# A change to a kernel

A Trainium2 kernel in raw Bass. Each change is traced through the code before it is run; then its result is given, and at the end why.

## The inputs

From the reference program:

~~~python
kernel_name = 'mk_gnn_ffn_d4_gnn_r32_7aec33'
~~~

The reference program's inputs, by name, type and shape:

~~~text
x: float32 [3125, 256]
src: int32 [53125]
dst: int32 [53125]
edge_attr_3: float32 [53125, 3]
edge_weight: float32 [53125]
L0_gnn_W_neigh: float32 [256, 256]
L0_gnn_W_self: float32 [256, 256]
L0_gnn_b_self: float32 [256]
L0_ffn_attention_mask: float32 [8, 1, 1, 128]
L0_ffn_wr: float32 [256, 1]
L0_ffn_br: float32 [1]
L0_ffn_w1: float32 [256, 1024]
L0_ffn_b1: float32 [1024]
L0_ffn_w2: float32 [1024, 256]
L0_ffn_b2: float32 [256]
L1_gnn_W: float32 [256, 256]
L1_gnn_a_src: float32 [8, 32]
L1_gnn_a_dst: float32 [8, 32]
L1_gnn_edge_W: float32 [256, 3]
L1_gnn_edge_b: float32 [256]
L1_gnn_bias: float32 [256]
L1_ffn_gate_w: float32 [256, 8]
L1_ffn_gate_b: float32 [8]
L1_ffn_w1: float32 [8, 256, 1024]
L1_ffn_b1: float32 [8, 1024]
L1_ffn_w2: float32 [8, 1024, 256]
L1_ffn_b2: float32 [8, 256]
L2_gnn_weight_l: float32 [256, 256]
L2_gnn_bias_l: float32 [256]
L2_gnn_weight_r: float32 [256, 256]
L2_gnn_bias_r: float32 [256]
L2_ffn_gamma: float32 [256]
L2_ffn_beta: float32 [256]
L2_ffn_Wr: float32 [256, 8]
L2_ffn_br: float32 [8]
L2_ffn_W1: float32 [8, 256, 512]
L2_ffn_b1: float32 [8, 512]
L2_ffn_W2: float32 [8, 512, 256]
L2_ffn_b2: float32 [8, 256]
L3_gnn_W1: float32 [256, 128]
L3_gnn_b1: float32 [128]
L3_gnn_W2: float32 [128, 256]
L3_gnn_b2: float32 [256]
L3_ffn_W1: float32 [256, 1024]
L3_ffn_b1: float32 [1024]
L3_ffn_Wg: float32 [1024, 8]
L3_ffn_bg: float32 [8]
L3_ffn_Wd: float32 [8, 1024, 256]
L3_ffn_bd: float32 [8, 256]
~~~

## The kernel

This version passes the check below. Parts that the changes do not touch are left out, as marked.

~~~python
import concourse.bass as bass
from concourse import mybir
from concourse.bass import ds
from contextlib import ExitStack
F32, I32, U32 = mybir.dt.float32, mybir.dt.int32, mybir.dt.uint32
ALU, ACT, AX = mybir.AluOpType, mybir.ActivationFunctionType, mybir.AxisListType
P = 128
NODES, D = 3125, 256
EDGES = 53125
NT = 26
ROWS = NT * P
FULL = NODES // P
# ... lines 13 to 20 left out
LANES = 4
BF16 = mybir.dt.bfloat16
ST = 25
SRC = ST * P
BANKS = 7
REGS = 32
CELLS = BANKS * 512
TC = ET // 4
WT = CELLS // P
class Core:
    pass
def tensors(nc, g, stack):
    def sb(name, shape, dt=F32):
        return stack.enter_context(nc.sbuf_tensor(g.tag + name, shape, dt))
# ... lines 35 to 54 left out
    g.counts = nc.dram_tensor("edge_counts", (SRC * CELLS, 1), BF16).ap()
    g.counts_in = [nc.alloc_semaphore(f"counts_in{k}") for k in range(LANES)]
    g.share_cell, g.shares = sb("share_cell", [P, ET], I32), sb("shares", [P, ET])
    g.weights = nc.dram_tensor("edge_weights", (CELLS * SRC, 1), F32).ap()
    g.weights_in = [nc.alloc_semaphore(f"weights_in{k}") for k in range(LANES)]
# ... lines 60 to 62 left out
        sem = lambda n: nc.alloc_semaphore(g.tag + n)
# ... lines 64 to 72 left out
        block = stack.enter_context(nc.Block(g.tag + "load_graph"))
        @block.sync
        def _(sp):
            sp.dma_start(g.dstc[:, :], a.dst_cols).then_inc(idx_loaded, 16)
            sp.dma_start(g.srcc[:, 0:ET], a.src_cols).then_inc(idx_loaded, 16)
            sp.wait_ge(x_cleared, 1)
            for lo, hi, piece in zip(g.x_cuts, g.x_cuts[1:], g.x_in):
                sp.dma_start(g.x[:, lo:hi, :], a.x[lo * P:hi * P, :].rearrange("(t p) d -> p t d", p=P)).then_inc(piece, 16)
            sp.dma_start(g.x[0:REST, FULL, :], a.x[FULL * P:NODES, :]).then_inc(g.x_in[-1], 16)
        @block.gpsimd
        def _(pool):
            nc.gpsimd.memset(g.ident[:, :], 0.0).then_inc(ident0, 1)
            nc.gpsimd.iota(g.iota[:, :], [[1, 2 * P]], base=0, channel_multiplier=0,
                           allow_small_or_imprecise_dtypes=True).then_inc(consts, 1)
            nc.gpsimd.iota(g.node_id[:, :], [[P, NT]], base=0, channel_multiplier=1,
                           allow_small_or_imprecise_dtypes=True).then_inc(consts, 1)
            pool.wait_ge(ident0, 1)
            nc.gpsimd.affine_select(out=g.ident[:, :], in_=g.ident[:, :], compare_op=ALU.not_equal, fill=1.0,
                                    base=0, pattern=[[-1, P]], channel_multiplier=1).then_inc(consts, 1)
# ... lines 92 to 110 left out
        def _(pe):
            pe.wait_ge(win, 2)
            pe.wait_ge(consts, 7)
            nc.tensor.matmul(g.ps[0][:, 0:ET], g.ones[0:1, :], first[0:1, :, :].rearrange("o p k -> o (p k)"), start=True, stop=True).then_inc(win_sum, 1)
def landed(eng, lanes, t):
    eng.wait_ge(lanes[t % LANES], 16 * (t // LANES + 1))
def place_counts(nc, g, pool, lo, hi):
    for t in range(lo, hi):
        if t >= LANES:
            landed(pool, g.counts_in, t - LANES)
        nc.gpsimd.indirect_dma_start(g.counts, bass.IndirectOffsetOnAxis(ap=g.cell[:, t:t + 1].bitcast(U32), axis=0),
                                     g.repeats[:, t:t + 1], None).then_inc(g.counts_in[t % LANES], 16)
def place_weights(nc, g, pool, lo, hi):
    for t in range(lo, hi):
        if t >= LANES:
            landed(pool, g.weights_in, t - LANES)
        nc.gpsimd.indirect_dma_start(g.weights, bass.IndirectOffsetOnAxis(ap=g.share_cell[:, t:t + 1].bitcast(U32), axis=0),
                                     g.shares[:, t:t + 1], None).then_inc(g.weights_in[t % LANES], 16)
# ... lines 129 to 134 left out
        sem = lambda n: nc.alloc_semaphore(g.tag + n)
        stat, aggr, root, inv, shifted, normed, scaled, stored = (sem("ln_" + n) for n in ("stat", "aggr", "root", "inv", "shifted", "normed", "scaled", "stored"))
        shift = stack.enter_context(nc.sbuf_tensor(g.tag + "ln_shift", [P, NT], F32))
        block = stack.enter_context(nc.Block(g.tag + "layer_norm"))
# ... lines 139 to 179 left out
        def _(sp):
            if meanwhile is not None:
                meanwhile(sp)
            by_tile = table.rearrange("(t p) d -> p t d", p=P)
            pieces = ((0, 6), (6, LN_FIRST), (LN_FIRST, 21), (21, NT))
            for lo, hi in pieces:
                sp.wait_ge(scaled, min(hi, BY_ACT))
                if hi > BY_ACT:
                    sp.wait_ge(normed, hi - BY_ACT)
                sp.dma_start(by_tile[:, lo:hi, :], g.xn[:, lo:hi, :]).then_inc(stored, 16)
            sp.wait_ge(stored, 16 * len(pieces))
# ... lines 191 to 206 left out
def turn_sums(nc, g, name, chunks, den_t=None, den=None):
    with ExitStack() as stack:
        turned, back = nc.alloc_semaphore(g.tag + name + "_turned"), [nc.alloc_semaphore(g.tag + name + f"_back{k}") for k in range(2)]
        block = stack.enter_context(nc.Block(g.tag + name + "_turn_sums"))
        W, acc = chunks * P, g.acc[:, :, :].rearrange("p t d -> p (t d)")
        @block.tensor
        def _(pe):
            for t in range(NT):
                if t >= 4:
                    pe.wait_ge(back[t % 2], (t - 4) // 2 + 1)
                for c in range(chunks):
                    last = nc.tensor.transpose(g.ps[t % 4][:, c * P:(c + 1) * P], g.acct[:, c, t * P:(t + 1) * P], g.ident[:, :])
                if den is not None:
                    last = nc.tensor.transpose(g.ps[t % 4][:, W:W + HEADS], den_t[:, t * P:(t + 1) * P], g.ident[0:HEADS, 0:HEADS])
                last.then_inc(turned, 1)
        @block.vector
        def _(dve):
            for t in range(0, NT, 2):
                dve.wait_ge(turned, t + 1)
                last = nc.vector.tensor_copy(acc[:, t * W:(t + 1) * W], g.ps[t % 4][:, 0:W])
                if den is not None:
                    last = nc.vector.tensor_copy(den[:, t, :], g.ps[t % 4][:, W:W + HEADS])
                last.then_inc(back[0], 1)
            dve.wait_ge(back[0], NT // 2)
        @block.scalar
        def _(act):
            for t in range(1, NT, 2):
                act.wait_ge(turned, t + 1)
                last = nc.scalar.activation(acc[:, t * W:(t + 1) * W], g.ps[t % 4][:, 0:W], ACT.Copy)
                if den is not None:
                    last = nc.scalar.activation(den[:, t, :], g.ps[t % 4][:, W:W + HEADS], ACT.Copy)
                last.then_inc(back[1], 1)
            act.wait_ge(back[1], NT // 2)
# ... lines 240 to 242 left out
        sem = lambda n: nc.alloc_semaphore(g.tag + name + n)
        staged = [sem(f"_staged{k}") for k in range(K)]
        turned, lhs_ready, product, used = sem("_turned"), sem("_lhs_ready"), sem("_product"), sem("_used")
        rows = stack.enter_context(nc.sbuf_tensor(g.tag + name + "_rows", [P, 2, K, chunks * P], F32))
        lhs = stack.enter_context(nc.sbuf_tensor(g.tag + name + "_lhs", [P, 2, K * chunks * P], F32))
        block = stack.enter_context(nc.Block(g.tag + name))
# ... lines 249 to 254 left out
        def _(sp):
            if meanwhile is not None:
                meanwhile(sp)
        @block.gpsimd
        def _(pool):
            if any(who == "pool" for who, f in stage):
                with nc.gpsimd.Fori(0, NT // 2) as i:
                    for s in range(2):
                        staging(pool, "pool", 2 * i + s, s)
# ... lines 264 to 296 left out
        def _(act):
            act.sem_inc(lhs_ready, 2)
            with nc.scalar.Fori(0, NT // 2) as i:
                for s in range(2):
                    t = 2 * i + s
                    staging(act, "act", t, s)
                    act.wait_ge(turned, t + 3)
                    act.wait_ge(product, t + 1)
                    nc.scalar.activation(lhs[:, s, :], g.ps[s][:, 0:K * chunks * P], ACT.Copy).then_inc(lhs_ready, 1)
# ... lines 306 to 321 left out
def load_weights(nc, g, name, pairs):
    with ExitStack() as stack:
        loaded = nc.alloc_semaphore(g.tag + name + "_loaded")
        block = stack.enter_context(nc.Block(g.tag + name + "_load"))
        @block.sync
        def _(sp):
            for dst, src in pairs:
                sp.dma_start(dst, src).then_inc(loaded, 16)
            sp.wait_ge(loaded, 16 * len(pairs))
def loads(nc, g, name, pairs):
    loaded = nc.alloc_semaphore(g.tag + name + "_loaded")
# ... lines 333 to 349 left out
        sb = lambda n, s: stack.enter_context(nc.sbuf_tensor(g.tag + n, s, F32))
# ... lines 351 to 358 left out
def layer0_sums(nc, g, a, table, w_self, b_self, inv):
    key_bytes = nc.dram_tensor("key_bytes", (3, ET * P), BF16).ap()
    with ExitStack() as stack:
        sem = lambda n: nc.alloc_semaphore(g.tag + "sum_" + n)
        sb = lambda n, s, d=F32: stack.enter_context(nc.sbuf_tensor(g.tag + "sum_" + n, s, d))
        gathered = [sem(f"gathered{u}") for u in range(U)]
        key_in = [sem(f"key_in{k}") for k in range(2)]
        zeroed, weights_in, shared = sem("weights_zeroed"), sem("weights_in"), sem("shared")
        cleared, negated, far, hot, summed, added, rows_in_, row_key, stored, step, numbered, last_seen, lined, spread, ones_cast = (sem(n) for n in (
            "cleared", "negated", "far", "hot", "tile_summed", "tile_added", "rows_in", "row_key", "stored", "step", "numbered", "last_seen", "lined", "spread", "ones_cast"))
        matched, counted, turned, lifted, product, used, done = (sem(n) for n in (
            "matched", "counted", "turned", "lifted", "product", "used", "done"))
# ... lines 371 to 382 left out
        block = stack.enter_context(nc.Block(g.tag + "sum_edges"))
# ... lines 384 to 386 left out
        def _(sp):
# ... lines 388 to 397 left out
            for c in range(NG0):
# ... lines 399 to 405 left out
                if c == 0:
                    sp.wait_ge(cleared, 2)
                sp.dma_start(*clears[c]).then_inc(zeroed, 16)
            for to, of in clears[NG0:]:
                sp.dma_start(to, of).then_inc(zeroed, 16)
            sp.wait_ge(zeroed, 16 * len(clears))
        @block.gpsimd
        def _(pool):
            nc.gpsimd.iota(own[:, :], [[1, ET]], base=NODES, channel_multiplier=0, allow_small_or_imprecise_dtypes=True).then_inc(numbered, 1)
            for t in range(ET):
                if t >= U:
                    pool.wait_ge(summed, (t - U) // 2 + 1)
                nc.gpsimd.indirect_dma_start(rows[:, t % U, :], None, table,
                                             bass.IndirectOffsetOnAxis(ap=g.srcc[:, t:t + 1].bitcast(U32), axis=0)).then_inc(gathered[t % U], 16)
        @block.tensor
        def _(pe):
# ... lines 422 to 456 left out
            for t in range(ET):
# ... lines 458 to 468 left out
                pe.wait_ge(hot, p + 1)
                if p >= 4:
                    pe.wait_ge(added, p - 3)
# ... lines 472 to 476 left out
                last.then_inc(summed, 1)
            count(NG0 - 1)
        @block.scalar
        def _(act):
            def far_from(p):
                if p >= 2:
                    act.wait_ge(hot, p - 1)
# ... lines 484 to 486 left out
                last.then_inc(far, 1)
            act.wait_ge(negated, 1)
            far_from(0)
            for t in range(ET):
                if t % 2 == 0:
# ... lines 492 to 494 left out
                    if p >= 4:
                        act.wait_ge(summed, p - 3)
                    act.wait_ge(far, p + 1)
                    nc.scalar.activation(onehot[:, p % 4, :], dist[:, p % 2, :], ACT.Relu, bias=g.ones[:, 0:1], scale=-1.0).then_inc(hot, 1)
# ... lines 499 to 503 left out
        def _(dve):
            base = [nc.vector.alloc_register(g.tag + f"sum_base{u}") for u in range(REGS)]
            nc.vector.tensor_scalar(minus_local[:, :], g.local[:, 0:ET], -1.0, None, ALU.mult).then_inc(negated, 1)
# ... lines 507 to 522 left out
            nc.vector.memset(zeros[:, :], 0.0).then_inc(cleared, 1)
            nc.vector.memset(g.acct[:, :, :], 0.0).then_inc(cleared, 1)
# ... lines 525 to 540 left out
            nc.vector.scalar_tensor_tensor(out=low_cell[:, :], in0=srcf[:, :], scalar=float(CELLS), in1=own[:, :], op0=ALU.mult, op1=ALU.add).then_inc(step, 1)
# ... lines 542 to 556 left out
            dve.wait_ge(cleared, 2)
# ... lines 558 to 579 left out
            for t in range(ET):
# ... lines 581 to 595 left out
                dve.wait_ge(summed, p + 1)
                if p:
                    dve.wait_ge(added, p)
                nc.vector.tensor_tensor(g.acct[:, :, ds(b, 2 * P)], g.acct[:, :, ds(b, 2 * P)], sums(p), ALU.add).then_inc(added, 1)
# ... lines 600 to 607 left out
def layer0_neighbours(nc, g, w_neigh, inv):
    with ExitStack() as stack:
        product, added = nc.alloc_semaphore(g.tag + "nb_product"), nc.alloc_semaphore(g.tag + "nb_added")
        block = stack.enter_context(nc.Block(g.tag + "neighbours"))
        @block.tensor
        def _(pe):
            for t in range(NT):
                if t >= 8:
                    pe.wait_ge(added, t - 7)
                for c in range(2):
                    last = nc.tensor.matmul(g.ps[t % 8][:, 0:D], g.acct[:, c, t * P:(t + 1) * P], w_neigh[:, c, :], start=(c == 0), stop=(c == 1))
                last.then_inc(product, 1)
        @block.vector
        def _(dve):
            for t in range(NT):
                dve.wait_ge(product, t + 1)
                nc.vector.scalar_tensor_tensor(out=g.x[:, t, :], in0=g.ps[t % 8][:, 0:D], scalar=inv[:, t:t + 1], in1=g.x[:, t, :],
                                               op0=ALU.mult, op1=ALU.add).then_inc(added, 1)
            dve.wait_ge(added, NT)
class NormTurn:
    def __init__(self, nc, g, name, stack, xnt):
        self.nc, self.g, self.xnt = nc, g, xnt
        self.stat, self.aggr, self.root, self.inv, self.shifted, self.by_act, self.by_dve, self.turned, self.placed = (nc.alloc_semaphore(g.tag + name + n) for n in (
# ... lines 631 to 692 left out
def layer0_ffn(nc, g, a, table):
    scratch = nc.dram_tensor("score_scratch", (ROWS,), F32).ap()
    with ExitStack() as stack:
        sb = lambda n, s: stack.enter_context(nc.sbuf_tensor(g.tag + n, s, F32))
# ... lines 697 to 703 left out
        with ExitStack() as s2:
            sem = lambda n: nc.alloc_semaphore(g.tag + "mod_" + n)
            ranked, selected, hidden, active, summed, used, passed, biased, gated = (sem(n) for n in
                ("ranked", "selected", "hidden", "active", "summed", "used", "passed", "biased", "gated"))
            above, ahead, same = (s2.enter_context(nc.sbuf_tensor(g.tag + n, [P, NT], F32)) for n in ("above", "ahead", "same"))
            junk = s2.enter_context(nc.sbuf_tensor(g.tag + "rank_junk", [P, 3, ROWS], F32))
            before = s2.enter_context(nc.sbuf_tensor(g.tag + "before", [P, P], F32))
# ... lines 711 to 716 left out
            def _(pool):
                nc.gpsimd.affine_select(out=before[:, :], in_=g.ones[:, :], compare_op=ALU.is_gt, fill=0.0, base=0,
                                        pattern=[[-1, P]], channel_multiplier=1).then_inc(passed, 1)
                place_weights(nc, g, pool, 0, PLACED[0])
                for t in range(0, NT):
                    front.normed(pool, t)
                    nc.gpsimd.tensor_tensor(g.x[:, t, :], g.x[:, t, :], g.xn[:, t, :], ALU.add).then_inc(passed, 1)
                place_weights_beside(nc, g, pool, PLACED[0], PLACED[1], hidden, 5, NF * (ROWS // G))
            @block.sync
            def _(sp):
                for dst, src in weights:
                    sp.dma_start(dst, src).then_inc(loaded, 16)
                sp.wait_ge(copied, 1)
                sp.dma_start(scratch.rearrange("(t p) -> t p", p=P), score_rows[:, :]).then_inc(stored, 16)
                sp.wait_ge(stored, 16)
                sp.dma_start(srow[:, :], across(scratch)).then_inc(across_in, 16)
            @block.tensor
            def _(pe):
                pe.sem_inc(hidden, 4)
                for i in range(0, ROWS // G):
# ... lines 737 to 753 left out
                    for s in range(-(-w // P)):
# ... lines 755 to 760 left out
                        last.then_inc(summed, 1)
            @block.scalar
            def _(act):
                front.scalar(act)
                act.sem_inc(active, 4)
                act.sem_inc(summed, 2)
                act.sem_inc(used, 2)
                for i in range(0, ROWS // G):
                    w = min(G, NODES - i * G)
                    for f in range(NF):
                        act.wait_ge(hidden, NF * i + f + 5)
                        if f == 0:
                            act.wait_ge(summed, 2 * i + 2)
                        nc.scalar.activation(ht[:, f, 0:w], g.ps[f % 4][:, 0:w], ACT.Gelu_apprx_tanh,
                                             bias=b1[:, f:f + 1]).then_inc(active, 1)
                    for s in range(-(-w // P)):
                        act.wait_ge(summed, 2 * i + s + 3)
                        nc.scalar.activation(g.acc[:, ds(2 * i + s, 1), :], g.ps[4 + s][:, 0:D], ACT.Copy).then_inc(used, 1)
            @block.vector
            def _(dve):
# ... lines 781 to 826 left out
                def add_bias(t):
                    dve.wait_ge(used, t + 3)
                    nc.vector.tensor_tensor(g.acc[:, t, :], g.acc[:, t, :], b2[:, :], ALU.add).then_inc(biased, 1)
                add_bias(0)
                for t in range(ST):
                    if t + 1 < ST:
                        add_bias(t + 1)
                    dve.wait_ge(biased, t + 1)
# ... lines 835 to 848 left out
        sb = lambda n, s, d=F32: stack.enter_context(nc.sbuf_tensor(g.tag + n, s, d))
# ... lines 850 to 858 left out
        sb = lambda n, s, d=F32: stack.enter_context(nc.sbuf_tensor(g.tag + n, s, d))
# ... lines 860 to 1029 left out
def edge_scores(nc, g, hs, a, attr_parts, w_rows, htable, kept, alpha, dst_chunks, ids):
    with ExitStack() as stack:
        sem = lambda n: nc.alloc_semaphore(g.tag + "s_" + n)
# ... lines 1033 to 1035 left out
        hot, looked, encoded, relued, based, mixed, reduced, totalled, leaked = (sem(n) for n in (
            "hot", "looked_up", "encoded", "relued", "based", "mixed", "reduced", "totalled", "leaked"))
        sb = lambda n, s, d=F32: stack.enter_context(nc.sbuf_tensor(g.tag + "s_" + n, s, d))
# ... lines 1039 to 1044 left out
        block = stack.enter_context(nc.Block(g.tag + "edge_scores"))
        hflat = hs[:, :, :].rearrange("p t d -> p (t d)")
        @block.gpsimd
        def _(pool):
            for t in range(ET):
                if t >= U and t % Q == 0:
                    pool.wait_ge(put[t // Q % PARTS], 16 * (t // U))
                nc.gpsimd.indirect_dma_start(rows[:, t % U, :], None, htable,
                                             bass.IndirectOffsetOnAxis(ap=g.srcc[:, t:t + 1].bitcast(U32), axis=0)).then_inc(gathered[t % U], 16)
# ... lines 1054 to 1079 left out
        def _(pe):
            window = [nc.tensor.alloc_register(g.tag + f"pe_window{u}") for u in range(REGS)]
            for t in range(ET):
# ... lines 1083 to 1091 left out
                pe.wait_ge(hot, t + 1)
# ... lines 1093 to 1099 left out
        def _(act):
            for t in range(ET):
                act.wait_ge(encoded, t + 1)
                if t >= 4:
                    act.wait_ge(mixed, t - 3)
                nc.scalar.activation(enc[:, t % 4, :], g.ps[t % 4][:, 0:D], ACT.Relu).then_inc(relued, 1)
        @block.vector
        def _(dve):
            nc.vector.memset(edge_attr[:, :, :], 1.0).then_inc(ones_set, 1)
            def build(t):
# ... lines 1110 to 1113 left out
                nc.vector.tensor_tensor(onehot_t[:, t % 4, :, :], dst[:, t // Q % PARTS, t % Q * P:(t % Q + 1) * P].unsqueeze(1).to_broadcast([P, 2, P]),
                                        ids[:, t, :].unsqueeze(2).to_broadcast([P, 2, P]), ALU.is_equal).then_inc(hot, 1)
# ... lines 1116 to 1157 left out
def edge_softmax(nc, g, alpha, dst):
    BIG = 1e30
    by_chunk = alpha[:, :, :].rearrange("p (c i) h -> p i c h", c=CH)
    with ExitStack() as stack:
        sem = lambda n: nc.alloc_semaphore(g.tag + "m_" + n)
        sb = lambda n, s, d=F32: stack.enter_context(nc.sbuf_tensor(g.tag + n, s, d))
        turned, placed, step, diff, ends, wide, expd, shared, back, home, breaks, barred, scanned, opened = (sem(n) for n in (
            "turned", "placed", "step", "diff", "ends", "wide", "exp", "shared", "back", "home", "breaks", "barred", "scanned", "opened"))
        ordered = ordered_scores(g)
        score, fwd, bwd = sb("score_t", [P, CE]), sb("fwd", [P, CE]), sb("bwd", [P, CE])
        fresh, fresh_b = g.acct[:, 0, :], g.acct[:, 1, :]
        edge, row = sb("chunk_edge", [P, 4]), sb("chunk_edge_row", [1, 4 * P])
# ... lines 1170 to 1181 stand in the diff
        def _(pe):
            for k, (q, m) in enumerate(groups):
                if k >= 4:
                    pe.wait_ge(placed, k - 3)
                for i in range(m):
                    last = nc.tensor.transpose(g.ps[k % 4][:, i * P:(i + 1) * P], ordered[:, q + i, :], g.ident[:, :])
                last.then_inc(turned, 1)
            pe.wait_ge(ends, 1)
            for r in range(4):
                last = nc.tensor.transpose(g.ps[4][0:1, r * P:(r + 1) * P], edge[:, r:r + 1], g.ident[:, :])
# ... lines 1192 to 1285 left out
            nc.vector.tensor_scalar(fwd[:, :], cur, edge[:, 3:4], carry[:, 0:1], ALU.is_equal, ALU.mult)
            done(nc.vector.tensor_scalar(fresh[:, :], cur, edge[:, 2:3], carry[:, 1:2], ALU.is_equal, ALU.mult))
            done(nc.vector.scalar_tensor_tensor(out=bwd[:, :], in0=bwd[:, :], scalar=1e-10, in1=fwd[:, :], op0=ALU.max, op1=ALU.add))
            done(nc.vector.tensor_tensor(bwd[:, :], bwd[:, :], fresh[:, :], ALU.add))
            for k, (q, m) in enumerate(groups):
                cols = slice(q * P, (q + m) * P)
                done(nc.vector.reciprocal(bwd[:, cols], bwd[:, cols]))
                nc.vector.tensor_tensor(score[:, cols], score[:, cols], bwd[:, cols], ALU.mult).then_inc(shared, 1)
RG = 6
def weighted_sum(nc, g, kept, weight, bias):
    with ExitStack() as stack:
# ... lines 1297 to 1309 stand in the diff
            for k in range(ET // Q):
# ... lines 1311 to 1325 stand in the diff
        @block.tensor
        def _(pe):
            for p in range(PAIRS):
                pe.wait_ge(hot, p + 1)
                if p >= 4:
                    pe.wait_ge(added, p - 3)
                pe.wait_ge(weighed, p + 1)
                for c in range(2):
                    nc.tensor.matmul(sums(p)[:, c, :], part[:, p % 4, 1, c * P:(c + 1) * P], onehot[:, p % 4, P:3 * P], start=True, stop=False)
                    last = nc.tensor.matmul(sums(p)[:, c, 0:P], part[:, p % 4, 0, c * P:(c + 1) * P], onehot[:, p % 4, 0:P], start=False, stop=True)
                last.then_inc(summed, 1)
            pe.wait_ge(added, PAIRS)
            for t in range(ST):
                if t >= 4:
                    pe.wait_ge(raised, t - 3)
# ... lines 1341 to 1344 left out
        def _(act):
            def far_from(p):
                if p >= 2:
                    act.wait_ge(hot, p - 1)
# ... lines 1349 to 1351 left out
                last.then_inc(far, 1)
            act.wait_ge(negated, 1)
            far_from(0)
            for p in range(PAIRS):
                if p + 1 < PAIRS:
                    far_from(p + 1)
                if p >= 4:
                    act.wait_ge(summed, p - 3)
                act.wait_ge(far, p + 1)
                nc.scalar.activation(onehot[:, p % 4, :], dist[:, p % 2, :], ACT.Relu, bias=g.ones[:, 0:1], scale=-1.0).then_inc(hot, 1)
        @block.vector
        def _(dve):
            base = [nc.vector.alloc_register(g.tag + f"base{u}") for u in range(REGS)]
            nc.vector.tensor_scalar(minus_local[:, :], g.local[:, 0:ET], -1.0, None, ALU.mult).then_inc(negated, 1)
            nc.vector.memset(g.acct[:, :, :], 0.0).then_inc(cleared, 1)
            dve.wait_ge(cleared, 1)
            LAG = 2
            def weigh(p):
                t = 2 * p
                if p >= 4:
                    dve.wait_ge(summed, p - 3)
                if t % Q == 0:
                    dve.wait_ge(loaded[t // Q % RG], 16 * (t // Q // RG + 1))
                nc.vector.tensor_tensor(part[:, p % 4, :, :].rearrange("p k (h d) -> p (k h) d", d=HD),
                                        rows[:, t // Q % RG, t % Q:t % Q + 2, :].rearrange("p k (h d) -> p (k h) d", d=HD),
                                        weight[:, t:t + 2, :].rearrange("p k h -> p (k h)").unsqueeze(2).to_broadcast([P, 2 * HEADS, HD]), ALU.mult).then_inc(weighed, 1)
            for p in range(LAG):
                weigh(p)
            for p in range(PAIRS):
# ... lines 1381 to 1386 left out
                dve.wait_ge(summed, p + 1)
                if p:
                    dve.wait_ge(added, p)
                nc.vector.tensor_tensor(g.acct[:, :, ds(b, 2 * P)], g.acct[:, :, ds(b, 2 * P)], sums(p), ALU.add).then_inc(added, 1)
            dve.wait_ge(biased, ST)
            for t in range(ST):
                dve.wait_ge(turned, t + 1)
                nc.vector.tensor_tensor(g.x[:, t, :], g.x[:, t, :], g.ps[4 + t % 4][:, 0:D], ALU.add).then_inc(raised, 1)
            dve.wait_ge(raised, ST)
# ... lines 1396 to 1398 left out
def route(nc, g, name, logits, picks, capacity, slots, r, src, table, place=None):
    with ExitStack() as stack:
        sem = lambda n: nc.alloc_semaphore(g.tag + name + n)
        sb = lambda n, s, d=F32: stack.enter_context(nc.sbuf_tensor(g.tag + name + n, s, d))
        step, masks, counted, shifted, expd, table_stored, sorted_hot, scaled_hot, inverted, idled = (sem(n) for n in (
            "_step", "_masks", "_counted", "_shifted", "_exp", "_table_stored", "_sorted_hot", "_scaled_hot", "_inverted", "_idled"))
        T, S = r.tiles, 5 if r.weighs else 2
# ... lines 1406 to 1420 left out
        block = stack.enter_context(nc.Block(g.tag + name))
# ... lines 1422 to 1424 left out
        def _(sp):
            if table is None:
                return
            sp.dma_start(table.rearrange("(t p) d -> p t d", p=P), src[:, :, :]).then_inc(table_stored, 16)
            sp.wait_ge(table_stored, 16)
# ... lines 1430 to 1443 left out
        def _(pe):
            pe.wait_ge(counted, 1)
            nc.tensor.matmul(g.ps[0][:, 0:NT * E], upto[:, :], every[:, :, :].rearrange("p t e -> p (t e)"), start=True, stop=True)
            nc.tensor.matmul(g.ps[1][:, 0:NT * E], g.ones[:, :], every[:, :, :].rearrange("p t e -> p (t e)"), start=True, stop=True).then_inc(counted, 1)
            for k in range(picks):
                pe.wait_ge(sorted_hot, (S + 1) * (k + 1))
                pe.wait_ge(scaled_hot, k + 1)
                for t in range(NT):
                    last = nc.tensor.matmul(g.ps[2][:, 0:S * T], hot_place[k][:, t, :], sets[k][:, t, :],
                                            start=(k == 0 and t == 0), stop=(k == picks - 1 and t == NT - 1))
            last.then_inc(inverted, 1)
        @block.scalar
        def _(act):
            act.wait_ge(shifted, 1)
            if picks == 1:
                nc.scalar.activation(expt[:, :, :], tmp[:, :, :], ACT.Exp).then_inc(expd, 1)
            else:
                nc.scalar.activation(z[:, :], z[:, :], ACT.Exp).then_inc(expd, 1)
            for k in range(picks):
                act.wait_ge(sorted_hot, (S + 1) * k + 1)
                nc.scalar.activation(sets[k][:, :, T:2 * T], hot_tile[k][:, :, :], ACT.Copy, scale=g.node_id[:, 0:1]).then_inc(scaled_hot, 1)
        @block.vector
        def _(dve):
# ... lines 1467 to 1521 left out
            for k in range(picks):
# ... lines 1523 to 1542 left out
                hot = [P, NT, T]
                nc.vector.tensor_tensor(hot_tile[k][:, :, :], g.iota[:, 0:T].unsqueeze(1).to_broadcast(hot),
                                        tile_f[:, :].unsqueeze(2).to_broadcast(hot), ALU.is_equal).then_inc(sorted_hot, 1)
# ... lines 1546 to 1549 left out
                nc.vector.tensor_tensor(sets[k][:, :, 0:T], hot_tile[k][:, :, :],
                                        g.iota[:, k * NT + 1:(k + 1) * NT + 1].unsqueeze(2).to_broadcast(hot), ALU.mult).then_inc(sorted_hot, 1)
                if r.weighs:
# ... lines 1553 to 1556 left out
                    for j in range(3):
                        nc.vector.tensor_tensor(sets[k][:, :, (2 + j) * T:(3 + j) * T], hot_tile[k][:, :, :],
                                                parts[:, j, :].unsqueeze(2).to_broadcast(hot), ALU.mult).then_inc(sorted_hot, 1)
# ... lines 1560 to 1574 left out
def new_route(nc, g, stack, name, picks, rows, weighs=False):
    r = Route()
    sb = lambda n, s, d=F32: stack.enter_context(nc.sbuf_tensor(g.tag + name + n, s, d))
# ... lines 1578 to 1580 left out
    r.back = nc.dram_tensor(g.tag + name + "_back", (picks * ROWS + rows, D), F32).ap()
# ... lines 1582 to 1591 left out
def collect_rows(nc, g, name, r, picks, held, out=None):
    G = 4
    with ExitStack() as stack:
        sem = lambda n: nc.alloc_semaphore(g.tag + name + n)
        chunks = [(lo, min(lo + G, NT)) for lo in range(0, NT, G)]
        back_in, added, out_stored = [sem(f"_back_in{c}") for c in range(len(chunks))], sem("_added"), sem("_out_stored")
        block = stack.enter_context(nc.Block(g.tag + name + "_collect"))
        @block.sync
        def _(sp):
# ... lines 1601 to 1605 left out
            for lo, hi in chunks:
                sp.wait_ge(added, min(hi, ST))
# ... lines 1608 to 1613 left out
        def _(dve):
            n = 0
            for c, (lo, hi) in enumerate(chunks):
                dve.wait_ge(back_in[c], 16 * picks)
                if r.weighs:
                    nc.vector.tensor_tensor(g.x[:, lo:hi, :], g.x[:, lo:hi, :], held[0][:, lo:hi, :], ALU.add).then_inc(added, 1)
                    n += 1
                    continue
                for k in range(picks):
                    if k:
                        dve.wait_ge(added, n)
                    for t in range(lo, hi):
                        nc.vector.scalar_tensor_tensor(out=g.x[:, t, :], in0=held[k][:, t, :], scalar=r.weight[:, k, t:t + 1],
                                                       in1=g.x[:, t, :], op0=ALU.mult, op1=ALU.add).then_inc(added, 1)
                        n += 1
            dve.wait_ge(added, n)
def norm_gate(nc, g, name, wg, pairs, bias, logits, out, zeros, clears, g_cols=None, b_cols=None, start=None, place=None):
# ... lines 1631 to 1633 left out
    with ExitStack() as stack:
        sem = lambda n: nc.alloc_semaphore(g.tag + name + n)
        loaded, zero, cleared = sem("_loaded"), sem("_zero"), sem("_cleared")
        stat, aggr, root, inv, shifted, normed, scaled, widened = (sem(n) for n in (
            "_stat", "_aggr", "_root", "_inv", "_shifted", "_normed", "_scaled", "_widened"))
        turned, placed, product, lined, back, folded, summed = (sem(n) for n in (
            "_turned", "_placed", "_product", "_lined", "_back", "_folded", "_summed"))
        sb = lambda n, sh: stack.enter_context(nc.sbuf_tensor(g.tag + name + n, sh, F32))
# ... lines 1642 to 1644 left out
        block = stack.enter_context(nc.Block(g.tag + name))
        w = wide[:, 0, :, :] if twice else wg
        @block.sync
        def _(sp):
            for dst, src in pairs:
                sp.dma_start(dst, src).then_inc(loaded, 16)
            sp.wait_ge(zero, 1)
            for to, of in clears:
                sp.dma_start(to, of).then_inc(cleared, 16)
            if start is not None:
                start(sp)
            sp.wait_ge(loaded, 16 * len(pairs))
            sp.wait_ge(cleared, 16 * len(clears))
        @block.gpsimd
        def _(pool):
            nc.gpsimd.memset(zeros, 0.0).then_inc(zero, 1)
            if twice:
                pool.wait_ge(loaded, 16 * len(pairs))
                for c in range(2):
                    nc.gpsimd.tensor_scalar(wide[:, 0, c, :], wg[:, c, :], g_cols[:, c:c + 1], None, ALU.mult).then_inc(folded, 1)
                    nc.gpsimd.tensor_scalar(wide[:, 1, c, :], wg[:, c, :], b_cols[:, c:c + 1], None, ALU.mult).then_inc(folded, 1)
            if place is not None:
                place(pool)
        @block.tensor
        def _(pe):
# ... lines 1670 to 1695 left out
            for q in range(NQ + 2):
# ... lines 1697 to 1702 left out
                if q == 2:
# ... lines 1704 to 1709 left out
                    last.then_inc(summed, 1)
# ... lines 1711 to 1743 left out
        def _(dve):
# ... lines 1745 to 1770 left out
            dve.wait_ge(summed, 1)
# ... lines 1772 to 1787 left out
def layer1_ffn(nc, g, a, table):
    with ExitStack() as stack:
        sb = lambda n, s, d=F32: stack.enter_context(nc.sbuf_tensor(g.tag + n, s, d))
# ... lines 1791 to 1798 left out
        with ExitStack() as s2:
# ... lines 1800 to 1804 left out
            turned, xt_ready, hidden, active, product, copied, weighed, masked, guarded, capped, unfilled = (
                sem(n) for n in ("turned", "xt_ready", "hidden", "active", "product", "copied", "weighed", "masked", "guarded", "capped", "unfilled"))
# ... lines 1807 to 1886 left out
            def _(dve):
# ... lines 1888 to 1897 left out
                for e in range(E):
# ... lines 1899 to 1901 left out
                    for n in range(NR):
# ... lines 1903 to 1906 left out
                        nc.vector.tensor_scalar(v, v, r.slot_weight[:, e * NR + n:e * NR + n + 1], None, ALU.mult).then_inc(weighed, 1)
                        dve.wait_ge(weighed, NR * e + n + 1)
# ... lines 1909 to 1939 left out
def layer2_ffn(nc, g, a, table):
    with ExitStack() as stack:
        sb = lambda n, s, d=F32: stack.enter_context(nc.sbuf_tensor(g.tag + n, s, d))
# ... lines 1943 to 1963 left out
        with ExitStack() as s2:
# ... lines 1965 to 1968 left out
            turned, xt_ready, hidden, biased, active, turned_h, ht_ready, product, copied = (sem(n) for n in (
                "turned", "xt_ready", "hidden", "biased", "active", "turned_h", "ht_ready", "product", "copied"))
# ... lines 1971 to 1988 left out
            def _(pe):
# ... lines 1990 to 2001 left out
                def first_layer(i):
                    nc.tensor.reg_load(own, r.expert[0:1, ds(2 * i, 2)])
                    for s in range(2):
# ... lines 2005 to 2007 left out
                        pe.wait_ge(biased, t + 1)
# ... lines 2009 to 2043 left out
            def _(act):
                act.sem_inc(xt_ready, 2)
                for i in range(0, PAIRS):
# ... lines 2047 to 2054 left out
                    for s in range(2):
                        t = 2 * i + s
                        act.wait_ge(biased, t + 3)
                        nc.scalar.activation(h[:, s, :], h[:, s, :], ACT.Gelu).then_inc(active, 1)
            @block.vector
            def _(dve):
                own = [nc.vector.alloc_register(g.tag + f"dve_owner{s}") for s in range(2)]
                own2 = [nc.vector.alloc_register(g.tag + f"dve_owner_out{s}") for s in range(2)]
                dve.sem_inc(biased, 2)
                dve.sem_inc(ht_ready, 2)
                def add_bias(i):
                    nc.vector.reg_load(own, r.expert[0:1, ds(2 * i, 2)])
                    for s in range(2):
# ... lines 2068 to 2071 left out
                        nc.vector.tensor_tensor(h[:, s, :], g.ps[2 + s][:, :], b1[:, ds(e * H2, H2)], ALU.add).then_inc(biased, 1)
# ... lines 2073 to 2099 left out
def layer3_ffn(nc, g, a, table):
# ... lines 2101 to 2103 left out
    with ExitStack() as stack:
        sb = lambda n, s, d=F32: stack.enter_context(nc.sbuf_tensor(g.tag + n, s, d))
        r = new_route(nc, g, stack, "top", 1, T3 * P)
        w1, b1, wd, bd = sb("w1", [P, 2, H3]), sb("b1", [P, NF]), sb("wd", [P, NF, E * D]), g.acc[:, :, :].rearrange("p t d -> p (t d)")[:, 0:E * D]
        with ExitStack() as s1:
# ... lines 2109 to 2111 left out
            with ExitStack() as s2:
# ... lines 2113 to 2119 left out
                hidden, active, product, lifted, summed, used, loaded, no_nodes, blank_cols, cols_ready, fold_ready = (sem(n) for n in (
                    "hidden", "active", "product", "lifted", "summed", "used", "loaded", "no_nodes", "blank_cols", "cols_ready", "fold_ready"))
# ... lines 2122 to 2131 left out
                blank, pads_cleared = sem("blank"), sem("pads_cleared")
                zeros = s2.enter_context(nc.sbuf_tensor(g.tag + "zero_row", [P, D], F32))
                @block.gpsimd
                def _(pool):
                    nc.gpsimd.memset(zeros[:, :], 0.0).then_inc(blank, 1)
                @block.sync
                def _(sp):
                    for dst, src in weights:
                        sp.dma_start(dst, src).then_inc(loaded, 16)
                    sp.wait_ge(blank, 1)
# ... lines 2142 to 2157 left out
                def _(pe):
# ... lines 2159 to 2178 left out
                    def fold_quarters(i):
# ... lines 2180 to 2186 left out
                        last.then_inc(summed, 1)
# ... lines 2188 to 2229 left out
                def _(act):
                    front.scalar(act)
                    act.sem_inc(active, 4)
                    for i in range(NI):
                        w = width(i)
                        if i >= 2:
                            act.wait_ge(product, i - 1)
                            act.wait_ge(rows_turned, 4 * (i - 1))
                        for f in range(NF):
                            act.wait_ge(hidden, NF * i + f + 5)
                            nc.scalar.activation(ht[:, i % 2, f, 0:w], g.ps[f % 4][:, 0:w], ACT.Gelu, bias=b1[:, f:f + 1]).then_inc(active, 1)
                @block.vector
                def _(dve):
# ... lines 2243 to 2259 left out
                    for i in range(NI):
# ... lines 2261 to 2264 left out
                        if i >= 1:
                            dve.wait_ge(summed, i)
# ... lines 2267 to 2269 left out
                        dve.wait_ge(summed, i + 1)
# ... lines 2271 to 2322 left out
            def _(act):
                for t in range(T3):
                    if t >= 4:
                        act.wait_ge(product, t // 2 * 2 - 2)
                    act.wait_ge(turned[0], t + 1)
                    to, of = lift(t, 0)
                    nc.scalar.activation(to, of, ACT.Copy).then_inc(lifted[0], 1)
# ... lines 2330 to 2370 left out
class StepNorm:
    def __init__(self, nc, g, name, stack, cuts):
        self.nc, self.g, self.cuts = nc, g, cuts
        self.stat, self.aggr, self.root, self.inv, self.shifted, self.by_act, self.by_dve = (nc.alloc_semaphore(g.tag + name + n) for n in (
# ... lines 2375 to 2406 left out
def weighted_products(nc, g, a, table, bias, pairs):
# ... lines 2408 to 2410 left out
    with ExitStack() as stack:
        sem = lambda n: nc.alloc_semaphore(g.tag + "b_" + n)
        sb = lambda n, s, d=F32: stack.enter_context(nc.sbuf_tensor(g.tag + "b_" + n, s, d))
        loaded = [sem(f"loaded{k}") for k in range(S)]
        stored, listed, fetched, used, done, lifted, numbered, biased, held = (sem(n) for n in (
            "rows_stored", "listed", "fetched", "used", "done", "lifted", "numbered", "biased", "held"))
        norm = StepNorm(nc, g, "l2_norm", stack, (0, 4, LN_FIRST, NT))
        weights, extra, idx = sb("weights", [P, S, half]), sb("extra", [P, WT - whole, D]), sb("idx", [P, WT - whole, 2], I32)
        block = stack.enter_context(nc.Block(g.tag + "weighted_products"))
# ... lines 2420 to 2424 left out
        def _(sp):
# ... lines 2426 to 2428 left out
            for lane in g.weights_in:
                sp.wait_ge(lane, 16 * (ET // LANES))
# ... lines 2431 to 2448 left out
        def _(pool):
            nc.gpsimd.memset(idx[:, :, :], 0).then_inc(numbered, 1)
            pool.wait_ge(numbered, 1)
            nc.gpsimd.iota(idx[0:rest, 0, :], [[0, 2]], base=whole * P, channel_multiplier=1).then_inc(numbered, 1)
            pool.wait_ge(stored, 16)
            pool.wait_ge(listed, 16 * (WT - whole))
            for k in range(WT - whole):
                nc.gpsimd.indirect_dma_start(extra[:, k, :], None, table,
                                             bass.IndirectOffsetOnAxis(ap=idx[:, k, 0:1].bitcast(U32), axis=0)).then_inc(fetched, 16)
            place_counts(nc, g, pool, COUNTED[0], COUNTED[1])
# ... lines 2459 to 2476 left out
        def _(act):
            norm.scalar(act)
            for h in range(2):
                for b in range(8):
                    if b < 7:
                        act.wait_ge(done, 7 * h + b + 1)
                    else:
                        act.wait_ge(used, WT * (h + 1))
                    at = h * half + b % 4 * w
                    nc.scalar.activation(g.acct[:, b // 4, at:at + w], g.ps[b][:, 0:w], ACT.Copy).then_inc(lifted, 1)
        @block.vector
        def _(dve):
            norm.vector(dve)
            norm.normed(dve, norm.BY_ACT - 1)
            norm.normed(dve, NT - 1)
            dve.wait_ge(held, 16 * len(pairs))
            nc.vector.tensor_tensor(bias[:, 0, :], bias[:, 0, :], bias[:, 1, :], ALU.add).then_inc(biased, 1)
            dve.wait_ge(biased, 1)
            nc.vector.tensor_tensor(g.x[:, 0:ST, :], g.x[:, 0:ST, :], bias[:, 0, :].unsqueeze(1).to_broadcast([P, ST, D]), ALU.add).then_inc(biased, 1)
            dve.wait_ge(biased, 2)
def layer2_sums(nc, g, wl, wr):
    with ExitStack() as stack:
        turned, placed, product, added, stat, aggr = (nc.alloc_semaphore(g.tag + "o_" + n) for n in ("turned", "placed", "product", "added", "stat", "aggr"))
        xnt = stack.enter_context(nc.sbuf_tensor(g.tag + "o_xnt", [P, 4, 2, P], F32))
        block = stack.enter_context(nc.Block(g.tag + "layer2_sums"))
        AHEAD = 3
        @block.gpsimd
        def _(pool):
            place_counts(nc, g, pool, COUNTED[1], COUNTED[2])
        @block.tensor
        def _(pe):
# ... lines 2508 to 2515 left out
            for t in range(ST):
                if t + AHEAD < ST:
                    turn(t + AHEAD)
                if t >= 4:
                    pe.wait_ge(added, t - 3)
# ... lines 2521 to 2528 left out
        def _(act):
            for t in range(ST):
                act.wait_ge(turned, t + 1)
                if t >= 4:
                    act.wait_ge(product, t - 3)
                nc.scalar.activation(xnt[:, t % 4, :, :], g.ps[t % 4][:, 0:D].rearrange("p (c n) -> p c n", c=2), ACT.Copy).then_inc(placed, 1)
        @block.vector
        def _(dve):
            def statistics(t):
                dve.wait_ge(added, t + 1)
# ... lines 2539 to 2542 left out
            for t in range(ST):
                dve.wait_ge(product, t + 1)
                nc.vector.tensor_tensor(g.x[:, t, :], g.x[:, t, :], g.ps[4 + t % 4][:, 0:D], ALU.add).then_inc(added, 1)
# ... lines 2546 to 2555 left out
        sb = lambda n, s: stack.enter_context(nc.sbuf_tensor(g.tag + n, s, F32))
# ... lines 2557 to 2570 left out
class Front:
    def __init__(self, nc, g, a, stack, k):
        sem = lambda n: nc.alloc_semaphore(g.tag + "front_" + n)
        sb = lambda n, s, d=F32: stack.enter_context(nc.sbuf_tensor(g.tag + "front_" + n, s, d))
        self.nc, self.g, self.a, self.k = nc, g, a, k
        (self.loaded, self.stat, self.aggr, self.root, self.inv, self.averaged, self.centred, self.scaled, self.turned, self.lhs_ready, self.product,
         self.evicted, self.high, self.middle, self.rested, self.low, self.listed, self.rooted, self.degrees, self.own_ready, self.owned, self.offset, self.biased) = (sem(n) for n in (
            "loaded", "stat", "aggr", "root", "inv", "averaged", "centred", "scaled", "turned", "lhs_ready", "product",
            "evicted", "high", "middle", "rested", "low", "listed", "rooted", "degrees", "own_ready", "owned", "offset", "biased"))
# ... lines 2580 to 2588 left out
    def gpsimd(self, pool):
# ... lines 2590 to 2594 left out
        for t in range(ST):
            nc.gpsimd.tensor_tensor(g.x[:, t, :], g.x[:, t, :], k.b2[:, :], ALU.add).then_inc(self.biased, 1)
        pool.wait_ge(self.biased, ST)
# ... lines 2598 to 2717 left out
class Middle:
    def __init__(self, nc, g, stack, k):
        sem = lambda n: nc.alloc_semaphore(g.tag + "mid_" + n)
        self.nc, self.g, self.k = nc, g, k
        self.turned, self.added, self.scaled, self.shifted, self.relued, self.high, self.rested, self.middle, self.low = (sem(n) for n in (
            "turned", "added", "scaled", "shifted", "relued", "high", "rested", "middle", "low"))
# ... lines 2724 to 2730 left out
    def tensor(self, pe):
# ... lines 2732 to 2736 left out
        pe.wait_ge(self.added, BANKS)
# ... lines 2738 to 2757 left out
    def vector(self, dve):
        nc, g, hs, parts = self.nc, self.g, self.k.hs, self.k.parts
        for b in range(BANKS):
            lo, hi = self.span(b)
            dve.wait_ge(self.turned, b + 1)
            nc.vector.tensor_tensor(hs[:, lo:hi], hs[:, lo:hi], g.ps[b][:, 0:hi - lo], ALU.add).then_inc(self.added, 1)
        def shift(b):
            lo, hi = self.span(b)
            n, v = (hi - lo) // C3, hs[:, lo:hi].rearrange("p (t d) -> p t d", d=C3)
            dve.wait_ge(self.added, b + 1)
# ... lines 2768 to 2782 left out
def count_products(nc, g, name, lead, parts, owners, out, own=None):
    S = 5
    with ExitStack() as stack:
        sem = lambda n: nc.alloc_semaphore(g.tag + name + n)
        sb = lambda n, s, d=F32: stack.enter_context(nc.sbuf_tensor(g.tag + name + n, s, d))
        loaded = [sem(f"_loaded{k}") for k in range(S)]
        used, lifted, turned, cut, left, done, out_ready = (sem(n) for n in (
            "_used", "_lifted", "_turned", "_cut", "_left", "_done", "_out_ready"))
        counts, extra = sb("_counts", [P, S, CELLS], BF16), sb("_extra", [P, ET])
        extra_parts, extra_rest = sb("_extra_parts", [TC, 3, 4 * C3], BF16), g.xn[0:TC, 0:2, :].rearrange("p t d -> p (t d)")
        lead = lead(stack)
        block = stack.enter_context(nc.Block(g.tag + name))
# ... lines 2795 to 2798 left out
        def _(sp):
            lead.sync(sp)
            for lane in g.counts_in:
                sp.wait_ge(lane, 16 * (ET // LANES))
            for s in range(ST):
                if s >= S:
                    sp.wait_ge(used, s - S + 1)
                sp.dma_start(counts[:, s % S, :], g.counts[s * P * CELLS:(s + 1) * P * CELLS, :].rearrange("(p n) o -> p (n o)", p=P)).then_inc(loaded[s % S], 16)
        @block.tensor
        def _(pe):
            lead.tensor(pe)
            for s in range(ST):
# ... lines 2811 to 2817 left out
                for k in range(3):
                    for b in range(BANKS):
                        last = nc.tensor.matmul(g.ps[b][:, 0:cells(b)], parts[:, k, s * P:(s + 1) * P], counts[:, s % S, b * 512:b * 512 + cells(b)],
# ... lines 2821 to 2854 left out
        def _(pool):
            lead.gpsimd(pool)
# ... lines 2857 to 2869 left out
def layer3_gnn(nc, g, a, table):
    with ExitStack() as stack:
        sb = lambda n, s, d=F32: stack.enter_context(nc.sbuf_tensor(g.tag + n, s, d))
# ... lines 2873 to 2882 left out
        with ExitStack() as s2:
            product, placed = nc.alloc_semaphore(g.tag + "end_product"), nc.alloc_semaphore(g.tag + "end_placed")
            block = s2.enter_context(nc.Block(g.tag + "gcn_end"))
            @block.tensor
            def _(pe):
                for t in range(ST):
                    if t >= 8:
                        pe.wait_ge(placed, t - 7)
                    nc.tensor.matmul(g.ps[t % 8][:, 0:D], out[:, t * P:(t + 1) * P], w2[:, :], start=True, stop=True).then_inc(product, 1)
            @block.vector
            def _(dve):
                for t in range(ST):
                    dve.wait_ge(product, t + 1)
                    nc.vector.scalar_tensor_tensor(out=g.x[:, t, :], in0=g.ps[t % 8][:, 0:D], scalar=dinv[:, t:t + 1], in1=g.x[:, t, :],
                                                   op0=ALU.mult, op1=ALU.add).then_inc(placed, 1)
                dve.wait_ge(placed, ST)
# ... lines 2899 to 2961 left out
~~~

## The check

Each version is built for the chip and then run in the instruction-level simulator with its race detector on. The run must end, and the outputs must be finite and agree with the reference within bounds. A version can fail by a data race, a semaphore race, a deadlock, NaN or inf, wrong values, a read of memory that it has not written, or a refusal by the build. The simulator fills memory that was never written with NaN and refuses most reads of bytes that still belong to an earlier tile.

## Change 1, to the kernel above

~~~diff
--- before.py
+++ after.py
@@ -1170,12 +1170,23 @@
         dist, same, before = sb("dist", [P, P], I32), sb("same_head", [P, P], I32), sb("chunk_mask", [P, 2, P])
         cand, cand2, carry, same_f, dist_f = sb("cand", [P, 2, P]), sb("cand2", [P, 2, P]), sb("carry", [P, 2]), sb("same_f", [P, P]), sb("dist_f", [P, P])
         goes_on = sb("goes_on", [P, 2, P])
+        blank, zeroed = sem("blank"), sem("counts_zeroed")
+        no_edges = sb("no_edges", [P, CELLS], BF16)
         block = stack.enter_context(nc.Block(g.tag + "edge_softmax"))
         groups = [(q, min(4, CT - q)) for q in range(0, CT, 4)]
         HALF = 4
         CUT = 4 * HALF * P
+        @block.sync
+        def _(sp):
+            sp.wait_ge(blank, 1)
+            for c in range(ST):
+                if c >= 4:
+                    sp.wait_ge(zeroed, 16 * (c - 3))
+                sp.dma_start(g.counts[c * P * CELLS:(c + 1) * P * CELLS, :].rearrange("(p n) o -> p (n o)", p=P), no_edges[:, :]).then_inc(zeroed, 16)
+            sp.wait_ge(zeroed, 16 * ST)
         @block.gpsimd
         def _(pool):
+            nc.gpsimd.memset(no_edges[:, :], 0.0).then_inc(blank, 1)
             nc.gpsimd.iota(dist[:, :], [[-1, P]], base=0, channel_multiplier=1).then_inc(diff, 1)
             place_weights(nc, g, pool, PLACED[2], PLACED[3])
         @block.tensor
@@ -1297,13 +1308,12 @@
         sem = lambda n: nc.alloc_semaphore(g.tag + "w_" + n)
         sb = lambda n, s, d=F32: stack.enter_context(nc.sbuf_tensor(g.tag + "w_" + n, s, d))
         loaded = [sem(f"loaded{k}") for k in range(RG)]
-        weighed, summed, added, cleared, negated, far, hot, blank, zeroed, biased, turned, raised = (sem(n) for n in (
-            "weighed", "summed", "added", "cleared", "negated", "far", "hot", "blank", "counts_zeroed", "biased", "turned", "raised"))
+        weighed, summed, added, cleared, negated, far, hot, biased, turned, raised = (sem(n) for n in (
+            "weighed", "summed", "added", "cleared", "negated", "far", "hot", "biased", "turned", "raised"))
         rows, part = sb("rows", [P, RG, Q, D]), sb("part", [P, 4, 2, D])
         onehot, dist, minus_local = sb("onehot", [P, 4, 3 * P]), sb("dist", [P, 2, 3 * P]), sb("minus_local", [P, ET])
         PAIRS = ET // 2
         sums = lambda p: g.ps[p % 4][:, :].rearrange("p (c n) -> p c n", c=2)
-        no_edges = sb("no_edges", [P, CELLS], BF16)
         block = stack.enter_context(nc.Block(g.tag + "weighted_sum"))
         @block.sync
         def _(sp):
@@ -1311,15 +1321,8 @@
                 if k >= RG:
                     sp.wait_ge(weighed, Q // 2 * (k - RG + 1))
                 sp.dma_start(rows[:, k % RG, :, :], kept[k]).then_inc(loaded[k % RG], 16)
-                if k % 4 == 3 and k // 4 < ST:
-                    if k == 3:
-                        sp.wait_ge(blank, 1)
-                    c = k // 4
-                    sp.dma_start(g.counts[c * P * CELLS:(c + 1) * P * CELLS, :].rearrange("(p n) o -> p (n o)", p=P), no_edges[:, :]).then_inc(zeroed, 16)
-            sp.wait_ge(zeroed, 16 * ST)
         @block.gpsimd
         def _(pool):
-            nc.gpsimd.memset(no_edges[:, :], 0.0).then_inc(blank, 1)
             for t in range(ST):
                 nc.gpsimd.tensor_tensor(g.x[:, t, :], g.x[:, t, :], bias[:, :], ALU.add).then_inc(biased, 1)
             place_weights_beside(nc, g, pool, PLACED[3], PLACED[4], summed, 1, PAIRS)
~~~

### Trace

1. The hunks, in order.
 - `edge_softmax` gains semaphores `blank` and `zeroed` (names `m_blank`, `m_counts_zeroed`) and a buffer `no_edges`, [128, 3584] BF16.
 - `edge_softmax` gains a `@block.sync` body: wait on `blank`, 25 DMAs from `no_edges` to `g.counts`, waits on `zeroed` inside the loop from `c = 4`, and a last wait for 16 * ST.
 - The pool body of `edge_softmax` gains a memset of `no_edges`, placed before the iota of `dist`.
 - `weighted_sum` loses its `blank`, `zeroed` and `no_edges`.
 - The sync loop of `weighted_sum` loses its zero DMAs, its wait on `blank` and its wait on `zeroed`. Its pool body loses the memset.

2. New buffer and names. CELLS = 7 * 512 = 3584, so `no_edges` takes 7168 bytes per partition. The old buffer was the same size in `weighted_sum`, where it stood beside `part` (4 * 2 * 256 * 4 = 8192 bytes), `onehot` (4 * 384 * 4 = 6144), `dist` (3072) and the six-slot `rows`. In `edge_softmax` it stands beside `score`, `fwd`, `bwd` and several [P, P]-sized masks. Some of the lines that hold other allocations are left out, so a total cannot be formed. Does a prefix collide? The semaphores get `m_` and the buffer is named by `g.tag + "no_edges"`. The old buffer had `w_no_edges`, and no printed line declares the new name elsewhere. No refusal follows from the printed lines.

3. Is the source written before it is read? Pool runs `nc.gpsimd.memset(no_edges[:, :], 0.0).then_inc(blank, 1)` and SP runs `sp.wait_ge(blank, 1)` before its first DMA. `blank` has this one increment on the printed lines, attached to the memset itself, so its completion orders all 25 reads. GpSimd writing BF16 to SBUF is an ordinary memset, and PSUM is not involved. Nothing rewrites `no_edges` in the printed code. That suspicion closes on the `blank` pair. The neighbour after it on Pool is the iota into `dist`, a different tensor, so the two share no bytes.

4. Addresses. `c` runs 0 to 24. Each destination slice is 128 * 3584 = 458752 cells, starting at 0 for c = 0, at 5505024 for c = 12 and at 11010048 for c = 24, ending at 11468800. The tensor has SRC * CELLS = 3200 * 3584 = 11468800 cells. After the rearrange, both sides are [128, 3584] BF16. No cast is needed from SP, no slice overlaps another, and the last ends exactly at the bound. The descriptors fit too: 128 rows of 7168 contiguous bytes are far from the 65,535-per-engine limit.

5. Who else touches `g.counts` meanwhile? Pool calls `place_weights(nc, g, pool, PLACED[2], PLACED[3])`, which scatters to `g.weights`, another DRAM tensor. The printed calls of `place_counts` stand in `weighted_products` and `layer2_sums`, and the reads in `count_products`. The new body ends with `sp.wait_ge(zeroed, 16 * ST)`, that is 400, which is exactly 25 * 16. SP cannot leave its body before all zeroes have landed. The move to an earlier block therefore leaves the data order between clearing and scattering sound on the printed code.

6. The waits inside the loop. The lines are `if c >= 4:`, `sp.wait_ge(zeroed, 16 * (c - 3))`, and then the DMA with `.then_inc(zeroed, 16)`. All 25 DMAs share one semaphore.
 - c = 0, 1, 2, 3: four DMAs are issued with no wait, so up to 64 counts can arrive.
 - c = 4: the wait is for 16. It means that DMA 0 has landed, yet DMAs 0, 1, 2 and 3 are all in flight and each can supply those counts.
 - c = 12: the wait is for 144 while DMAs 0 to 11 have been issued, up to 192 counts. Completion of any later DMA in flight can fill the place of an earlier one.
 - c = 24: the wait is for 336 with 24 DMAs issued, up to 384 counts.
 Question: does SP's issue order pin which DMA meets each threshold? The Trainium skill's DMA page says that completion is not FIFO per issuing engine, since a DMA spreads over up to 16 engines that finish independently. It also says that with two DMAs in flight on one semaphore a wait for a multiple of 16 can pass before the earlier one has fully landed, and it asks for one semaphore per in-flight slot. Here the 128-row APs give k = 16, so each DMA contributes sixteen separate +1 writes. At c = 4 the value 16 can be DMA 0 complete, or four increments from each of four DMAs. The threshold is thus met by different increments on different schedules.

7. Is that harmless because no data depends on the intermediate wait? `no_edges` is constant and the destinations are disjoint, so an early pass only issues another DMA sooner. The values of `g.counts` come out zero either way, which rules out wrong values and a data race from this spot. The check, however, counts a semaphore race separately, and the wait itself is ambiguous whatever follows it. The printed code keeps such waits apart: `landed(eng, lanes, t)` uses `lanes[t % LANES]` with at most one DMA outstanding per lane, and the row loads use `loaded[k % RG]`. The old clearing code never waited on a partial `zeroed`; its only wait was for the full 16 * ST, which is unambiguous because all increments are needed. The new partial wait is the first printed one on a single semaphore with four DMAs outstanding. The finding stands: a semaphore race at c = 4.

8. Deadlock. At c = 4 at least 64 counts will arrive, and at c = 24 at least 384 against 336. No wait is unsatisfiable, and the last needs exactly 400. `blank` comes from Pool's first instruction, which waits for nothing of SP on the printed lines. No hang follows.

9. Removals in `weighted_sum`. The waits on `blank` and `zeroed` went together with the memset and the DMAs, so no orphan wait remains in the printed body. The remaining SP loop keeps `sp.wait_ge(weighed, Q // 2 * (k - RG + 1))` and the per-slot `loaded`. `weigh(p)` still waits for `loaded[t // Q % RG]`, and every `loaded` count goes to its own slot. Pool now starts with the bias additions, whose `biased` count is met by `dve.wait_ge(biased, ST)` as before. Nothing there was fed by the removed lines.

10. Weighing. Bounds, source initialization, the full final wait and the removal all close. The one fault met is the partial wait `sp.wait_ge(zeroed, 16 * (c - 3))` with several DMAs raising the same semaphore. It is present at the first trip that waits, on every schedule, and the detector is expected to report it there. A lesser risk to this forecast is that the detector treats one queue's DMA increments as ordered, in which case the version would pass. The forecast is a semaphore race.

Verdict before the run: it fails with a semaphore race (chance of passing: 14 in 100).

### Result

The version failed with a semaphore race.

~~~text
SemaphoreRace: SP (I-28971) waits for semaphore $194 layer1_gnn_m_counts_zeroed >= 16, which can be met by SP (I-28966) (incremented it to 16) and also by SP (I-28969) (incremented it to 64): on hardware the wait may pass after either.
~~~

## Trying a fix

Step 6 found it. I-28971 is the `c = 4` wait for 16; I-28966, reaching 16, is DMA 0, and I-28969, reaching 64, is DMA 3. A wait must count every DMA issued before it; every fourth trip does so without new semaphores.

~~~diff
--- before.py
+++ after.py
@@ -1181,6 +1181,6 @@
             sp.wait_ge(blank, 1)
             for c in range(ST):
-                if c >= 4:
-                    sp.wait_ge(zeroed, 16 * (c - 3))
+                if c and c % 4 == 0:
+                    sp.wait_ge(zeroed, 16 * c)
                 sp.dma_start(g.counts[c * P * CELLS:(c + 1) * P * CELLS, :].rearrange("(p n) o -> p (n o)", p=P), no_edges[:, :]).then_inc(zeroed, 16)
             sp.wait_ge(zeroed, 16 * ST)
~~~

At `c = 4, 8, ..., 24` the wait asks for 64 to 384, all that the DMAs issued so far can give. Every later increment is ordered after that wait, so none can replace a counted one. At most four DMAs stay in flight, and the end still needs 400. No space or semaphore is added. The remaining risk is a fault in left-out lines that the early stop hid. Chance of passing: 91 in 100.

The patched version passed the check.

The simulator's pass bears out that draining every fourth trip removes the ambiguous wait; the patched version was not run on a chip. The patch cures the fault and gives up the sliding overlap, since the queue empties before each next group. "A wait must count every DMA issued before it" is too strict: an increment that the wait does not count is safe also when it is ordered after the increments that the wait counted, and with one semaphore per in-flight slot, as in `landed`, a wait can count the oldest alone.

## Why change 1 failed

The deciding rule, from the Trainium skill's DMA page, is that completion is not FIFO per issuing engine, so DMAs in flight on one semaphore can fill each other's count. Before the change, the clearing DMAs were waited for only by their full total.

A chip's wait could pass early too, but no data would suffer: `no_edges` is constant, the destinations are disjoint, and the failing version's last wait for 16 * ST still needs every increment. What a chip can lose is the limit of four DMAs in flight, which an early pass can exceed (not run).

The trace in hindsight. The forecast was right. Step 6 decided it, and step 7 rightly separated the ambiguous wait from data harm. Recounted: 12 DMAs issued before the wait at c = 12 give 192 against 144, 24 before c = 24 give 384 against 336, the full total is 400, and 25 * 458752 = 11468800 cells. The result settles the doubt in step 10: the detector did not treat the increments of DMA 0 and DMA 3, both issued by SP, as ordered. The patched version keeps the moved buffer and the moved clearing, so steps 2 and 5, which rested partly on left-out lines, are borne out for that run of the simulator. No second fault was named.

To carry over. When a change throttles a stream of DMAs by waiting on a partial count of one semaphore, look for DMAs issued before that wait that it does not count; unless their increments are ordered after the counted ones, use a semaphore per in-flight slot or wait for the full count of all DMAs issued so far.
